# A change to a kernel

A Trainium2 kernel in Tile. Each change is traced through the code before it is run; then its result is given, and at the end why.

## The inputs

From the reference program:

~~~python
kernel_name = 'mk_sandwich_d1_jaxref_r4_2899e7'
_drawn_inputs = setup_inputs
def setup_inputs(seed: int=0):
    np.random.seed(seed)
    _w = jnp.asarray
    def _L0_attn_setup():
        import jax, jax.numpy as jnp
        import numpy as np
        B, S, DIM, HD = (64, 200, 256, 128)
        BASE = 10000.0
        def _rope(t, cos, sin):
            tr = t[..., 0::2]
            ti = t[..., 1::2]
            rr = tr * cos - ti * sin
            ri = tr * sin + ti * cos
            return jnp.stack([rr, ri], axis=-1).reshape(t.shape)
        key = jax.random.key(seed)
        ks = jax.random.split(key, 5)
        x = jax.random.normal(ks[0], (B, S, DIM), jnp.float32)
        si = DIM ** (-0.5)
        so = HD ** (-0.5)
        wq = jax.random.normal(ks[1], (HD, DIM), jnp.float32) * si
        wk = jax.random.normal(ks[2], (HD, DIM), jnp.float32) * si
        wv = jax.random.normal(ks[3], (HD, DIM), jnp.float32) * si
        wo = jax.random.normal(ks[4], (DIM, HD), jnp.float32) * so
        return {'x': x, 'wq': wq, 'wk': wk, 'wv': wv, 'wo': wo}
    _L0_attn_in = _L0_attn_setup()
    def _L0_ffn_setup():
        import jax, jax.numpy as jnp
        import numpy as np
        EPS = 1e-09
        RMS_EPS = 1e-06
        TOP_K = 2
        LOOPS = 2
        def _rmsnorm(x, w):
            var = jnp.mean(x * x, axis=-1, keepdims=True)
            return x * jax.lax.rsqrt(var + RMS_EPS) * w
        def _swiglu(x, w1, w3, w2):
            h = jax.nn.silu(x @ w1) * (x @ w3)
            return h @ w2
        key = jax.random.key(seed)
        ks = jax.random.split(key, 5)
        B, S, D, F, E = (4, 512, 256, 512, 8)
        z = jax.random.normal(ks[0], (B, S, D), dtype=jnp.float32)
        norm_w = jnp.ones((D,), dtype=jnp.float32)
        router_w = jax.random.normal(ks[1], (D, E), dtype=jnp.float32) * 0.02
        w1 = jax.random.normal(ks[2], (E, D, F), dtype=jnp.float32) * 0.02
        w3 = jax.random.normal(ks[3], (E, D, F), dtype=jnp.float32) * 0.02
        w2 = jax.random.normal(ks[4], (E, F, D), dtype=jnp.float32) * 0.02
        return {'z': z, 'norm_w': norm_w, 'router_w': router_w, 'w1': w1, 'w3': w3, 'w2': w2}
    _L0_ffn_in = _L0_ffn_setup()
    _d = {'L0_attn_x': _L0_attn_in['x'], 'L0_attn_wq': _L0_attn_in['wq'], 'L0_attn_wk': _L0_attn_in['wk'], 'L0_attn_wv': _L0_attn_in['wv'], 'L0_attn_wo': _L0_attn_in['wo'], 'L0_ffn_norm_w': _L0_ffn_in['norm_w'], 'L0_ffn_router_w': _L0_ffn_in['router_w'], 'L0_ffn_w1': _L0_ffn_in['w1'], 'L0_ffn_w3': _L0_ffn_in['w3'], 'L0_ffn_w2': _L0_ffn_in['w2']}
    _x0 = _d['L0_attn_x']
    _d['L0_attn_x'] = jax.random.normal(jax.random.fold_in(jax.random.key(seed), 1), (2, 2048, 256), dtype=_x0.dtype)
    del _x0
    return _d
def setup_inputs(seed=0):
    import zlib
    import numpy as np
    out = dict(_drawn_inputs(seed))
    spreads = {'L0_ffn_norm_w': (1.0, 0.6)}
    factors = {'L0_ffn_router_w': 4.253, 'L0_ffn_w1': 3.705, 'L0_ffn_w3': 3.655, 'L0_ffn_w2': 3.656}
    for name, (base, spread) in spreads.items():
        noise = np.random.default_rng([zlib.crc32(name.encode()), seed]).standard_normal(out[name].shape)
        drawn = base * np.exp(spread * noise) if base else spread * noise
        out[name] = jnp.asarray(drawn.astype(out[name].dtype))
    for name, factor in factors.items():
        out[name] = (out[name] * factor).astype(out[name].dtype)
    return out
~~~

## The kernel

This version passes the check below. Parts that the changes do not touch are left out, as marked.

~~~python
# ... lines 1 to 3 stand in the diff
import concourse.tile as tile
from concourse import mybir
from concourse._compat import with_exitstack
from concourse.masks import make_identity
F32 = mybir.dt.float32
I32 = mybir.dt.int32
AF = mybir.ActivationFunctionType
ALU = mybir.AluOpType
AX = mybir.AxisListType
PSUM = bass.MemoryType.PSUM
DRAM = bass.MemoryType.DRAM
P = 128
G = 4
LN_EPS = 1e-5
RMS_EPS = 1e-6
TOPK_EPS = 1e-9
LOOPS = 2
# ... lines 21 to 38 left out
):
    nc = tc.nc
    ctx.enter_context(tc.manual_schedule())
    B, S, D = x.shape
    HD = wq.shape[0]
    E, _, F = w1.shape
    ND = D // P
    NF = F // P
    TB = G * P
    NT = S // P
    NBS = S // TB
    NB = B * NBS
    SCALE = 1.0 / math.sqrt(HD)
    T = B * NT
    NX = TOP_K * T + E - 1
    SPLIT = NT + 2
    GROUPS = ((0, SPLIT), (SPLIT, T))
    NM = max(t1 - t0 for t0, t1 in GROUPS)
    FULL = TOP_K * SPLIT
# ... lines 58 to 65 stand in the diff
    left = dict(side="left")
    right = dict(side="right")
    const = ctx.enter_context(tc.tile_pool(name="const", bufs=1, **left))
    wpool = ctx.enter_context(tc.tile_pool(name="experts", bufs=1, **left))
    small = ctx.enter_context(tc.tile_pool(name="small", bufs=4, **left))
    dram = ctx.enter_context(tc.tile_pool(name="scratch", bufs=1, space=DRAM))
    bigs = [ctx.enter_context(ExitStack()) for _ in range(B)]
# ... lines 73 to 79 stand in the diff
    ident = const.tile([P, P], F32, name="ident")
    make_identity(nc, ident)
    neg_half = const.tile([P, NM], F32, name="neg_half")
    nc.gpsimd.memset(neg_half, -0.5)
    ones = const.tile([P, max(P, E * NM)], F32, name="ones")
    nc.gpsimd.memset(ones, 1.0)
    before = const.tile([P, P], F32, name="before")
    order = const.tile([P, E, NM], F32, name="order")
# ... lines 88 to 94 stand in the diff
            in_=ones[:, :P],
            pattern=[[1, P]],
            compare_op=ALU.is_gt,
            fill=0.0,
            base=0,
            channel_multiplier=-1,
        )
        for e in range(E):
            nc.gpsimd.memset(order[:, e, :], float(E - e))
            nc.gpsimd.memset(index[:, e : e + 1], float(e))
        for t in range(NM):
# ... lines 106 to 112 stand in the diff
    mvs = const.tile([P, 3, T, 2], F32, name="mvs")
# ... lines 114 to 120 stand in the diff
        n = dst.shape[1]
        v = small.tile([P, G], F32, tag="rs_v", name="rs_v")
        nc.vector.tensor_scalar_add(v[:, :n], src, eps)
        nc.gpsimd.tensor_tensor(dst, v[:, :n], neg_half[:, :n], ALU.pow)
    def ln_stats(src, n, kept=None):
        st = small.tile([P, G, 6], F32, tag="ln_st", name="ln_st")
        if kept is None:
            mv = small.tile([P, G, 2], F32, tag="ln_mv", name="ln_mv")
            rstd = small.tile([P, G], F32, tag="ln_rstd", name="ln_rstd")
        else:
            k, t0 = kept
            mv = mvs[:, k, t0 : t0 + n, :]
            rstd = rds[:, k, t0 : t0 + n]
        for t in range(n):
            nc.vector.bn_stats(st[:, t, :], src[:, t, :])
            nc.vector.bn_aggr(mv[:, t, :], st[:, t, :])
        rsqrt(rstd[:, :n], mv[:, :n, 1], LN_EPS)
        return mv, rstd
    def ln_bias(mv, rstd, n):
        nb = small.tile([P, G], F32, tag="ln_nb", name="ln_nb")
        nc.vector.scalar_tensor_tensor(
            nb[:, :n], mv[:, :n, 0], -1.0, rstd[:, :n], ALU.mult, ALU.mult
        )
        return nb
# ... lines 145 to 160 left out
    def load_blocks(dst, rows, i, n, engines=(nc.sync,) * 4):
# ... lines 162 to 175 left out
            in_=src.rearrange("p (a c d) -> p a c d", a=4, c=n),
        )
    cleared = {}
# ... lines 179 to 218 stand in the diff
            ts = slice(self.t0, self.t0 + n)
            def col(a):
                return a.rearrange("p (t o) -> p t o", o=1).to_broadcast(full)
            def one(tag):
                return rpool.tile([P, NM], F32, tag=tag, name=tag)[:, :n]
            def by_token(tag):
                t = rpool.tile([P, E, NM], F32, tag=tag, name=tag)
                return t.rearrange("p e t -> p (e t)")[:, : n * E].rearrange(
                    "p (t e) -> p t e", e=E
                )
            mx, my, m1 = (mvs[:, k, ts, 0] for k in range(3))
            rx, ry, r1 = (rds[:, k, ts] for k in range(3))
            sd, sh, ms = one("fl_sd"), one("fl_sh"), one("fl_ms")
            acc, tmp = by_token("cum"), by_token("pos")
            nc.vector.tensor_mul(ms, mvs[:, 2, ts, 1], r1)
# ... lines 234 to 297 stand in the diff
            full = [P, E, self.n]
            m = rpool.tile([P, 1, NM], F32, tag=f"{tag}_m", name=f"{tag}_m")[:, :, : self.n]
            km = rpool.tile([P, 1, NM], F32, tag="km", name="km")[:, :, : self.n]
# ... lines 301 to 309 stand in the diff
            full = [P, E, n]
            by_t = "p e t -> p t e"
            s = self.tile_("sco")
            m = rpool.tile([P, 1, NM], F32, tag="lgm", name="lgm")[:, :, :n]
# ... lines 314 to 346 stand in the diff
                cumf, ones[:, : E * n], pc[:, 1, :], 0.0, ALU.mult, ALU.add
            )
            posf = rpool.tile([P, E * NM], F32, tag="pos", name="pos")[:, : E * n]
# ... lines 350 to 362 stand in the diff
            if self.g == 0:
                nc.vector.tensor_scalar_add(rest, num, -float(P))
                nc.vector.tensor_tensor(
                    more, rest.to_broadcast(full), steps[:, :, :n], ALU.is_ge
                )
            else:
# ... lines 369 to 371 left out
                nc.vector.tensor_tensor(
                    more, rest.to_broadcast(full), steps[:, :, :n], ALU.is_gt
                )
            nc.vector.tensor_reduce(tiles[:, :, 0], more, AX.X, ALU.add)
# ... lines 376 to 382 stand in the diff
                    self.over, tiles, -float(P), num, ALU.mult, ALU.add
                )
                nc.vector.tensor_scalar_add(
# ... lines 386 to 393 left out
            else:
# ... lines 395 to 401 left out
                nc.vector.scalar_tensor_tensor(
                    off, shared, float(P), off, ALU.mult, ALU.add
                )
                nc.vector.tensor_scalar(thr, shared, float(P), float(P), ALU.mult, ALU.add)
# ... lines 406 to 418 stand in the diff
                pf = rpool.tile([P, NM], F32, tag="pf", name="pf")[:, :n]
                nc.vector.tensor_reduce(pf, oh.rearrange(by_t), AX.X, ALU.add)
# ... lines 421 to 426 stand in the diff
            w = hi - self.lo
            where = tiles_i[:, self.lo : hi, :]
# ... lines 429 to 433 left out
            else:
                nc.vector.tensor_scalar(
# ... lines 436 to 451 stand in the diff
                )
            nc.vector.tensor_tensor(
                past[:, :, :E],
                self.of,
# ... lines 456 to 476 stand in the diff
                    z[:, :D], z[:, :D], self.rms[:, t : t + 1], nw, ALU.mult, ALU.mult
                )
# ... lines 479 to 485 stand in the diff
                i = nc.gpsimd.indirect_dma_start(
                    out=xs_d[self.loop],
                    out_offset=bass.IndirectOffsetOnAxis(ap=self.rows[k][:, t : t + 1], axis=0),
# ... lines 489 to 491 left out
                nc.gpsimd.memset(small.tile([1, 1], F32, tag="gap", name="gap"), 0.0)
                for other in (f"rows{self.loop}0", f"rows{self.loop}1", f"tiles{self.loop}"):
                    tc.declare_no_dep(i.ins, group=other, reason="other rows")
                tc.add_to_no_dep_group(group, i.ins)
                for j in cleared[self.loop]:
# ... lines 497 to 555 stand in the diff
            self.turn = turns[loop][0 if i < WHOLE else 1]
            self.first = self.second = None
        def load(self, other, engine):
# ... lines 559 to 565 stand in the diff
            loads.append(
                engine.dma_start(
                    out=xw[:, :n, :],
                    in_=rows[self.i * P : (self.i + n) * P, D:].rearrange("(a p) d -> p a d", p=P),
                )
            )
            one = self.i + n <= WHOLE
            for i in loads:
                if one:
                    tc.declare_no_dep(i.ins, group=f"rows{self.loop}1", reason="other rows")
                    tc.add_to_no_dep_group(f"tiles{self.loop}", i.ins)
                for turn in turns[self.loop][: 1 if one else 2]:
                    assert len(turn.scattered) == TOP_K * turn.n
                    for j in turn.scattered:
                        after(i, j)
            for k, job in enumerate((self, other)[:n]):
                job.xb, job.xw = xb[:, k, :], xw[:, k, :]
        def turned(self):
# ... lines 584 to 600 stand in the diff
                self.turn.expert[0:1, self.i - self.turn.lo : self.i - self.turn.lo + 1], min_val=0, max_val=E - 1
            )
            p1 = ps_h.tile([P, F], F32, tag="p1", name="p1")
            p3 = ps_h.tile([P, F], F32, tag="p3", name="p3")
# ... lines 605 to 625 left out
        def hidden_back(self):
            gb = fp.tile([P, 2, F], F32, tag="gb", name="gb", bufs=2)
            w = F // 4
            for b in range(4):
                nc.sync.dma_start(
                    out=gb[32 * b : 32 * (b + 1)].rearrange("t k (a d) -> t (k a) d", d=w),
                    in_=self.gd[:, b * w : (b + 1) * w].rearrange("(a t) d -> t a d", t=32),
                )
            self.gb, self.second.gb = gb[:, 0, :], gb[:, 1, :]
        def turn_hidden(self):
            self.gT = fp.tile([P, NF, P], F32, tag="gT", name="gT", bufs=3)
            turn_blocks(self.gT, self.gb)
        def mix(self):
            py = ps_y.tile([P, Z], F32, tag="y", name="py")
            w = Z if self.loop < LOOPS - 1 else D
            for f in range(NF):
                o = 2 * A + f * Z
                nc.tensor.matmul(
                    py[:, :w],
                    lhsT=self.gT[:, f, :],
                    rhs=wall[:, bass.ds(self.e, 1), o : o + w].rearrange("p o d -> p (o d)"),
                    start=(f == 0),
# ... lines 648 to 671 stand in the diff
        jobs[m].second, jobs[m + 1].first = jobs[m + 1], jobs[m]
    def load(m, engine=nc.sync):
        if m < NJ and jobs[m].i % 2 == 0:
            jobs[m].load(jobs[m + 1] if jobs[m].i + 1 < NX else None, engine)
    loaded = 0
    hold = [
        bigs[b].enter_context(tc.tile_pool(name=f"seq{b}", bufs=1, **(left if b else right)))
# ... lines 679 to 682 left out
    with tc.tile_pool(name="proj1", bufs=1, **left) as p1, tc.tile_pool(
        name="proj", bufs=2, **left
    ) as pp, tc.tile_pool(name="proj_t", bufs=3, space=PSUM) as ps_t, tc.tile_pool(
# ... lines 686 to 844 left out
    QG = 2
# ... lines 846 to 848 left out
    with tc.tile_pool(name="prob", bufs=9, **left) as pprob, tc.tile_pool(
        name="probT", bufs=4, **left
    ) as ppt, tc.tile_pool(name="att", bufs=2, **left) as pa, tc.tile_pool(
        name="att_s", bufs=NKC + 1, space=PSUM
    ) as ps_s, tc.tile_pool(name="att_t", bufs=2, space=PSUM) as ps_t, tc.tile_pool(
        name="att_o", bufs=1, space=PSUM
    ) as ps_o:
        sc, nms, s4s, prs, pts, pos, ys = {}, {}, {}, {}, {}, {}, {}
# ... lines 857 to 865 stand in the diff
            yield
            wT = pw.tile([P, ND, NF, 4, 32], F32, tag="wT", name="wT")
# ... lines 868 to 873 left out
            ps = ps_t.tile([P, NF, E], F32, tag="tp", name="tp_e")
# ... lines 875 to 952 left out
        def leave(p):
# ... lines 954 to 964 left out
            for i in range(QG):
                py = ps_o.tile([P, D + E], F32, tag="po", name="py")
                nc.tensor.matmul(
                    py, lhsT=oT[:, i * P : (i + 1) * P], rhs=woT, start=True, stop=True
                )
# ... lines 970 to 977 stand in the diff
                ln_apply(y[:, i, :], y[:, i, :], mv, rstd, i)
            nc.gpsimd.tensor_tensor(xr, xr, y, ALU.add)
            yield
            nc.sync.dma_start(out=x1d[p], in_=xr)
            yield
            mv, rstd = ln_stats(xr, QG, (2, q0))
# ... lines 984 to 995 stand in the diff
                exponents(u - NKC)
            p, a = divmod(u - LEAD, NS)
            if 0 <= p < NP:
                transposes(p, a)
# ... lines 1000 to 1009 stand in the diff
                values(p - 1, NS - 1)
                leaving.append(leave(p - 1))
                next(leaving[-1])
                if p == NP // B:
                    bigs[0].close()
                    rpool = ctx.enter_context(tc.tile_pool(name="route", bufs=1, **right))
                    spool = ctx.enter_context(tc.tile_pool(name="rows", bufs=2, **right))
# ... lines 1017 to 1024 left out
            elif 0 <= p < E and a < NS - 3:
                next(extending)
            if a == 0 and 0 <= p < E:
# ... lines 1028 to 1035 stand in the diff
    ps_h = ctx.enter_context(tc.tile_pool(name="ffn_h", bufs=2, space=PSUM))
    ps_y = ctx.enter_context(tc.tile_pool(name="ffn_y", bufs=2, space=PSUM))
    ps_r = ctx.enter_context(tc.tile_pool(name="ffn_r", bufs=2, space=PSUM))
    credit = 0
    def advance(beside, size):
        nonlocal credit
        credit = min(credit, 0) + size
        while credit > 0:
            credit -= next(beside, credit)
    def slot(m, beside):
# ... lines 1046 to 1057 stand in the diff
            jobs[m + 1].turned()
        if m < NJ:
            jobs[m].hidden()
# ... lines 1061 to 1072 stand in the diff
    for m in range(NJ + LAG + 1):
        if m in plan:
            assert next(beside, None) is None
            beside = plan[m]
        if m + AHEAD in (WHOLE - WHOLE % 2, NX, NX + WHOLE - WHOLE % 2):
            for _ in beside:
# ... lines 1079 to 1086 stand in the diff
        np.arange(0, hd, 2, dtype=np.float32) / np.float32(hd)
    )
    ang = np.zeros((seq, hd // 2), np.float32)
# ... lines 1090 to 1111 left out
    _, seq, _ = inputs["L0_attn_x"].shape
    arrays["rope_cos"], arrays["rope_sin"] = _rope_tables(seq, inputs["L0_attn_wq"].shape[0])
    args = [
        nc.dram_tensor(name, a.shape, mybir.dt.from_np(a.dtype), kind="ExternalInput").ap()
# ... lines 1116 to 1124 left out
~~~

## The check

Each version is built for the chip and then run in the instruction-level simulator with its race detector on. The run must end, and the outputs must be finite and agree with the reference within bounds. A version can fail by a data race, a semaphore race, a deadlock, NaN or inf, wrong values, a read of memory that it has not written, or a refusal by the build. The simulator fills memory that was never written with NaN and refuses most reads of bytes that still belong to an earlier tile. Tile gives a tile its slot at its first write; tiles of one tag take their slots in the order in which the code first writes them, while other ready work may be reordered; a deadlock over slots is found when the kernel is built. The race detector takes semaphore waits and drains, with what follows from them, as order. Queue order serves between TensorE's matmuls and transposes, except in the row-tile case below; on another engine it does not order a compute instruction's write after an earlier compute instruction's read, whatever the distance. It also counts as data races, when nothing orders them, two engines on one PSUM bank and 32-partition quadrant, reads included; two matmuls from different row tiles of one tiling mode into one bank and quadrant; and two Pool instructions in which different Q7 cores both read or both write the same 16 partitions, the cores being counted from each operand's start partition. A wait on an engine's compute instruction covers its earlier compute instructions. Most reads of SBUF or PSUM bytes last written under another tensor's name are refused, padding included.

## Change 1, to the kernel above

~~~diff
--- before.py
+++ after.py
@@ -1,3 +1,4 @@
+import itertools
 import math
 from contextlib import ExitStack
 import concourse.bass as bass
@@ -58,8 +59,7 @@
     WHOLE = FULL - (E - 1)
     Z = D + E
     WE = 2 * ND * F + NF * Z
-    R = D + E + 4
-    C_W, C_ID = D, D + E
+    R = D + 2 * E
     xb = x.rearrange("b s d -> (b s) d").rearrange("(n t p) d -> n p t d", t=G, p=P)
     x2 = x.rearrange("b s d -> (b s) d").rearrange("(n t p) d -> n p t d", t=2, p=P)
     ob = out.rearrange("b s d -> (b s) d").rearrange("(n t p) d -> n p t d", t=2, p=P)
@@ -73,7 +73,11 @@
     x1d = [
         dram.tile([P, 2, D], F32, name=f"x1d{i}", tag=f"x1d{i}") for i in range(T // 2)
     ]
-    zd = dram.tile([T * P + P, Z], F32, name="zd", tag="zd")
+    zd = dram.tile([T * P, D], F32, name="zd", tag="zd")
+    given = [
+        dram.tile([(NX + 2 * T) * P, Z if l < LOOPS - 1 else D], F32, name=f"given{l}", tag=f"given{l}")
+        for l in range(LOOPS)
+    ]
     def zrows(i):
         return zd[2 * i * P : 2 * (i + 1) * P, :].rearrange("(t p) d -> p t d", p=P)
     xs_d = [dram.tile([NX * P, R], F32, name=f"xs{l}", tag=f"xs{l}") for l in range(LOOPS)]
@@ -88,7 +92,8 @@
     steps = const.tile([P, E, NM], F32, name="steps")
     tiles_i = const.tile([P, NX, E], F32, name="tiles_i")
     index = const.tile([P, E], F32, name="index")
-    token = const.tile([P, T], I32, name="token")
+    place = const.tile([P, T], F32, name="place")
+    spare = const.tile([P, NX], F32, name="spare")
     def constants():
         nc.gpsimd.affine_select(
             out=before,
@@ -106,7 +111,17 @@
             nc.gpsimd.memset(steps[:, :, t], float(t * P))
         for i in range(NX):
             nc.gpsimd.memset(tiles_i[:, i, :], float(i))
-        nc.gpsimd.iota(token, pattern=[[P, T]], base=0, channel_multiplier=1)
+        token = yw.rearrange("p t e -> p (t e)")[:, :T].bitcast(I32)
+        nc.gpsimd.iota(
+            token.rearrange("p (a b) -> p a b", b=2),
+            pattern=[[4 * P, T // 2], [P, 2]],
+            base=NX * P,
+            channel_multiplier=1,
+        )
+        nc.vector.tensor_copy(place, token)
+        rows = yw.rearrange("p t e -> p (t e)")[:, T : T + NX].bitcast(I32)
+        nc.gpsimd.iota(rows, pattern=[[P, NX]], base=0, channel_multiplier=1)
+        nc.vector.tensor_copy(spare, rows)
     nw = const.tile([P, D], F32, name="nw")
     csum = const.tile([P, E], F32, name="csum")
     woT = const.tile([P, D + E], F32, name="woT")
@@ -114,7 +129,7 @@
     rds = const.tile([P, 3, T], F32, name="rds")
     yw = const.tile([P, T, E], F32, name="yw")
     xw = const.tile([P, T, E], F32, name="xw")
-    raw = const.tile([P, T, E], F32, name="raw")
+    raw = yw
     wr = const.tile([P, ND, E], F32, name="wr")
     wall = wpool.tile([P, E, WE], F32, name="wall")
     def rsqrt(dst, src, eps):
@@ -179,40 +194,42 @@
     SYNC = mybir.DependencyInfo(mybir.DependencyClass.Sync, mybir.DependencyReason.DATA)
     def after(i, j):
         tc.add_manual_dep(i.ins, j.ins.name, SYNC, reason="rows by index")
-    SLOT, HALF, THIRD = 6, 3, 2
-    adds = []
+    SLOT, HALF = 12, 6
+    sent = [[] for _ in range(LOOPS)]
     class Turn:
         def __init__(self, loop, g, other=None):
             self.loop, self.g, self.other = loop, g, other
             self.t0, t1 = GROUPS[g]
             self.n = t1 - self.t0
             self.scattered = []
-        def start(self):
-            n = self.n
-            self.lg = rpool.tile([P, E, NM], F32, tag="lg", name="lg")[:, :, :n]
-            self.rms = rpool.tile([P, NM], F32, tag="rms", name="rms", bufs=2)[:, :n]
-            self.z = spool.tile([P, NM, R], F32, tag="z", name="z", bufs=1)[:, :n, :]
+            self.sorting = False
+        def touched(self):
+            return (FULL + E - 1 if self.g == 0 else NX) - 1
+        def rows_(self):
+            self.z = spool.tile([P, NM, R], F32, tag="z", name="z", bufs=1)[:, : self.n, :]
             self.loaded = 0
         def load(self):
             i = self.loaded
             if 2 * i < self.n:
-                w = Z if self.loop else D
-                j = nc.sync.dma_start(
-                    out=self.z[:, 2 * i : 2 * i + 2, :w],
-                    in_=zrows(self.t0 // 2 + i)[:, :, :w],
-                )
-                self.unordered(j, self.touched(0) if self.loop else None)
+                nc.sync.dma_start(
+                    out=self.z[:, 2 * i : 2 * i + 2, :D], in_=zrows(self.t0 // 2 + i)
+                )
                 self.loaded += 1
-        def unordered(self, i, done=None):
-            keep = [] if done is None else [adds[done]]
-            tc.declare_no_dep(i.ins, group="adds", keep=keep, reason="rows of the other group")
-            tc.add_to_no_dep_group("loads", i.ins)
-            if done is not None:
-                tc.add_manual_dep(
-                    i.ins, adds[done].name, SYNC, reason="the last addition to these rows"
-                )
-        def touched(self, loop):
-            return loop * NX + (FULL + E if self.g == 0 else NX) - 1
+        def load_given(self, loop, i, engine):
+            w = given[loop].shape[1]
+            y = fp.tile([P, 4, Z], F32, tag="given", name="given", bufs=3)[:, :, :w]
+            r = NX * P + 4 * P * (self.t0 // 2 + i)
+            j = engine.dma_start(
+                out=y, in_=given[loop][r : r + 4 * P, :].rearrange("(a p) d -> p a d", p=P)
+            )
+            tc.declare_no_dep(
+                j.ins,
+                group=f"sent{loop}",
+                keep=[k.ins for k in sent[loop][: self.touched() + 1]],
+                reason="rows of the other group",
+            )
+            tc.add_to_no_dep_group(f"taken{loop}", j.ins)
+            return y
         def first_logits(self):
             n = self.n
             full = [P, n, E]
@@ -234,64 +251,77 @@
             nc.vector.tensor_mul(ms, ms, r1)
             nc.vector.tensor_scalar_add(ms, ms, RMS_EPS)
             nc.gpsimd.tensor_tensor(self.rms, ms, neg_half[:, :n], ALU.pow)
+            yield 3
             nc.vector.scalar_tensor_tensor(
                 sd, mvs[:, 0, ts, 1], LN_EPS, rx, ALU.add, ALU.mult
             )
-            yield THIRD
             nc.vector.tensor_mul(sh, my, ry)
             nc.vector.tensor_tensor(sh, mx, sh, ALU.subtract)
             nc.vector.tensor_tensor(sh, sh, m1, ALU.subtract)
+            yield 3
             nc.vector.tensor_tensor(acc, xw[:, ts, :], col(sd), ALU.mult)
             nc.vector.tensor_tensor(tmp, yw[:, ts, :], col(ry), ALU.mult)
-            yield THIRD
+            yield 3
             nc.vector.tensor_add(acc, acc, tmp)
             nc.vector.tensor_tensor(
                 tmp, csum.rearrange("p (o e) -> p o e", o=1).to_broadcast(full), col(sh), ALU.mult
             )
+            yield 3
             nc.vector.tensor_add(acc, acc, tmp)
             nc.vector.tensor_tensor(raw[:, ts, :], acc, col(r1), ALU.mult)
+            yield HALF
             nc.vector.tensor_tensor(
                 self.lg.rearrange("p e t -> p t e"), raw[:, ts, :], col(self.rms), ALU.mult
             )
+            yield 2
         def logits(self):
             n = self.n
-            for _ in range(3):
+            last = self.loop - 1
+            for _ in range(n // 2):
                 self.load()
+                yield SLOT
+            nc.vector.tensor_copy(self.z[:, :, D:Z], raw[:, self.t0 : self.t0 + n, :])
+            y = {i: self.load_given(last, i, nc.sync) for i in range(2)}
             yield SLOT
-            for i in range(n // 2):
-                self.load()
-                sq = rpool.tile([P, D], F32, tag="sq", name="sq")
-                nc.scalar.activation(
-                    sq, self.z[:, 2 * i, :D], AF.Square, accum_out=self.rms[:, 2 * i : 2 * i + 1]
-                )
-                sq = rpool.tile([P, D], F32, tag="sq2", name="sq2")
-                nc.vector.tensor_tensor_reduce(
-                    out=sq,
-                    in0=self.z[:, 2 * i + 1, :D],
-                    in1=self.z[:, 2 * i + 1, :D],
-                    op0=ALU.mult,
-                    op1=ALU.add,
-                    scale=1.0,
-                    scalar=0.0,
-                    accum_out=self.rms[:, 2 * i + 1 : 2 * i + 2],
-                )
-                yield THIRD
             ms = rpool.tile([P, NM], F32, tag="fl_ms", name="ms")[:, :n]
-            nc.vector.tensor_scalar(ms, self.rms, 1.0 / D, RMS_EPS, ALU.mult, ALU.add)
-            nc.gpsimd.tensor_tensor(self.rms, ms, neg_half[:, :n], ALU.pow)
-            acc = rpool.tile([P, E, NM], F32, tag="pos", name="acc").rearrange(
-                "p e t -> p (e t)"
-            )[:, : n * E].rearrange("p (t e) -> p t e", e=E)
-            nc.vector.tensor_add(
-                acc, self.z[:, :, D:Z], raw[:, self.t0 : self.t0 + n, :]
-            )
-            yield THIRD
+            done = 0
+            for i in range(n // 2 + 4):
+                if i - 4 >= 0 and ((i - 4) % 3 == 2 or i - 4 == n // 2 - 1):
+                    part = slice(done, 2 * (i - 3))
+                    done = part.stop
+                    w = part.stop - part.start
+                    nc.vector.tensor_scalar(
+                        ms[:, part], self.rms[:, part], 1.0 / D, RMS_EPS, ALU.mult, ALU.add
+                    )
+                    nc.gpsimd.tensor_tensor(
+                        self.rms[:, part], ms[:, part], neg_half[:, :w], ALU.pow
+                    )
+                if 0 <= i - 2 < n // 2:
+                    for t in range(2 * i - 4, 2 * i - 2):
+                        sq = rpool.tile([P, D], F32, tag="sq", name="sq")
+                        nc.scalar.activation(
+                            sq, self.z[:, t, :D], AF.Square, accum_out=self.rms[:, t : t + 1]
+                        )
+                    nc.sync.dma_start(
+                        out=zrows(self.t0 // 2 + i - 2), in_=self.z[:, 2 * i - 4 : 2 * i - 2, :D]
+                    )
+                if 0 <= i - 1 < n // 2:
+                    z = self.z[:, 2 * i - 2 : 2 * i, :Z]
+                    nc.gpsimd.tensor_tensor(z, z, y.pop(i - 1)[:, 2:, :], ALU.add)
+                if i < n // 2:
+                    z = self.z[:, 2 * i : 2 * i + 2, :Z]
+                    nc.vector.tensor_tensor(z, z, y[i][:, :2, :], ALU.add)
+                    if i + 2 < n // 2:
+                        y[i + 2] = self.load_given(last, i + 2, nc.sync)
+                yield 4
+            yield 4
             nc.vector.tensor_tensor(
                 self.lg.rearrange("p e t -> p t e"),
-                acc,
+                self.z[:, :, D:Z],
                 self.rms.rearrange("p (t o) -> p t o", o=1).to_broadcast([P, n, E]),
                 ALU.mult,
             )
+            yield 2
         def tile_(self, tag):
             return rpool.tile([P, E, NM], F32, tag=tag, name=tag)[:, :, : self.n]
         def first_of_largest(self, s, tag):
@@ -301,9 +331,11 @@
             oh = self.tile_(f"{tag}_oh")
             nc.vector.tensor_reduce(m[:, 0, :], s.rearrange("p e t -> p t e"), AX.X, ALU.max)
             nc.vector.tensor_tensor(oh, s, m.to_broadcast(full), ALU.is_equal)
+            yield 3
             nc.vector.tensor_mul(oh, oh, order[:, :, : self.n])
             nc.vector.tensor_reduce(km[:, 0, :], oh.rearrange("p e t -> p t e"), AX.X, ALU.max)
             nc.vector.tensor_tensor(oh, oh, km.to_broadcast(full), ALU.is_equal)
+            yield 4
             return m, oh
         def route(self, pool, tag):
             n = self.n
@@ -314,33 +346,43 @@
             nc.vector.tensor_reduce(m[:, 0, :], self.lg.rearrange(by_t), AX.X, ALU.max)
             nc.vector.tensor_tensor(s, self.lg, m.to_broadcast(full), ALU.subtract)
             nc.scalar.activation(s, s, AF.Exp)
-            yield THIRD
+            yield HALF
             nc.vector.tensor_reduce(m[:, 0, :], s.rearrange(by_t), AX.X, ALU.add)
             nc.vector.reciprocal(m, m)
             nc.vector.tensor_tensor(s, s, m.to_broadcast(full), ALU.mult)
-            m1, oh1 = self.first_of_largest(s, "t1")
-            yield THIRD
+            yield 4
+            m1, oh1 = yield from self.first_of_largest(s, "t1")
             s2 = self.tile_("sco2")
             nc.vector.scalar_tensor_tensor(s2, oh1, -2.0, s, ALU.mult, ALU.add)
-            m2, oh2 = self.first_of_largest(s2, "t2")
+            m2, oh2 = yield from self.first_of_largest(s2, "t2")
             ch = rpool.tile([P, E * NM], F32, tag="ch", name="ch")[:, : E * n]
             nc.vector.tensor_add(ch.rearrange("p (e t) -> p e t", e=E), oh1, oh2)
-            yield THIRD
-            pc = pool.tile([P, 2, E * NM], F32, tag=tag, name="pc")[:, :, : E * n]
-            nc.tensor.matmul(pc[:, 0, :], lhsT=before, rhs=ch, start=True, stop=True)
-            nc.tensor.matmul(pc[:, 1, :], lhsT=ones[:, :P], rhs=ch, start=True, stop=True)
             den = rpool.tile([P, 1, NM], F32, tag="den", name="den")[:, :, :n]
             nc.vector.tensor_add(den, m1, m2)
             nc.vector.tensor_scalar_add(den, den, TOPK_EPS)
             nc.vector.reciprocal(den, den)
+            yield HALF
+            pc = pool.tile([P, 2, E * NM], F32, tag=tag, name="pc")[:, :, : E * n]
+            nc.tensor.matmul(pc[:, 0, :], lhsT=before, rhs=ch, start=True, stop=True)
+            nc.tensor.matmul(pc[:, 1, :], lhsT=ones[:, :P], rhs=ch, start=True, stop=True)
             nc.vector.tensor_tensor(s, s, ch.rearrange("p (e t) -> p e t", e=E), ALU.mult)
             nc.vector.tensor_tensor(
-                self.z[:, :, D:Z],
+                self.z[:, :, D : D + E],
                 s.rearrange(by_t),
                 den.rearrange("p o t -> p t o").to_broadcast([P, n, E]),
                 ALU.mult,
             )
-            yield THIRD
+            nc.vector.scalar_tensor_tensor(
+                self.z[:, :, D + E :],
+                oh2.rearrange(by_t),
+                float(2 * P),
+                place[:, self.t0 : self.t0 + n]
+                .rearrange("p (t o) -> p t o", o=1)
+                .to_broadcast([P, n, E]),
+                ALU.mult,
+                ALU.add,
+            )
+            yield HALF
             cumf = rpool.tile([P, E * NM], F32, tag="cum", name="cum")[:, : E * n]
             cum = cumf.rearrange("p (e t) -> p e t", e=E)
             nc.vector.tensor_tensor_scan(
@@ -350,13 +392,14 @@
             pos = posf.rearrange("p (e t) -> p e t", e=E)
             nc.vector.tensor_tensor(posf, cumf, pc[:, 1, :], ALU.subtract)
             nc.vector.tensor_tensor(posf, posf, pc[:, 0, :], ALU.add)
+            yield 4
             def small_(tag):
                 return rpool.tile([P, E, 1], F32, tag=tag, name=tag)
             first, num = small_("first"), small_("num")
             nc.vector.memset(first[:, 0:1, 0], 0.0)
             nc.vector.tensor_copy(first[:, 1:, 0], cum[:, : E - 1, n - 1])
             nc.vector.tensor_tensor(num[:, :, 0], cum[:, :, n - 1], first[:, :, 0], ALU.subtract)
-            yield THIRD
+            yield 4
             more, tiles = self.tile_("sco2"), small_("tiles")
             end, off, thr, to = small_("end"), small_("off"), small_("thr"), small_("to")
             rest = small_("rest")
@@ -376,7 +419,7 @@
             nc.vector.tensor_tensor_scan(
                 end[:, :, 0], ones[:, :E], tiles[:, :, 0], 0.0, ALU.mult, ALU.add
             )
-            yield THIRD
+            yield 4
             if self.g == 0:
                 self.over, self.shared = small_("over"), small_("shared")
                 nc.vector.scalar_tensor_tensor(
@@ -406,13 +449,13 @@
                 nc.vector.tensor_tensor(to, end, tiles, ALU.subtract)
                 nc.vector.tensor_scalar_mul(to, to, float(P))
             nc.vector.tensor_tensor(to, to, thr, ALU.subtract)
-            yield THIRD
+            yield 4
             ge = self.tile_("cum")
             nc.vector.tensor_tensor(pos, pos, off.to_broadcast(full), ALU.add)
             nc.vector.tensor_tensor(ge, pos, thr.to_broadcast(full), ALU.is_ge)
             nc.vector.tensor_tensor(ge, ge, to.to_broadcast(full), ALU.mult)
             nc.vector.tensor_add(pos, pos, ge)
-            yield THIRD
+            yield 4
             self.rows = []
             for k, oh in enumerate((oh1, oh2)):
                 nc.vector.tensor_mul(oh, oh, pos)
@@ -421,6 +464,7 @@
                 pi = rpool.tile([P, NM], I32, tag=f"row{k}", name=f"row{k}", bufs=2)
                 nc.vector.tensor_copy(pi[:, :n], pf)
                 self.rows.append(pi)
+                yield 4
             self.end = end
         def tables(self):
             self.lo, hi = (0, FULL) if self.g == 0 else (WHOLE, NX)
@@ -436,16 +480,16 @@
                     past[:, :, 0:1], where[:, :, 0:1], self.other.shared[:, E - 1], None, ALU.is_gt
                 )
             nc.vector.tensor_tensor(past[:, :, 1:], where, spread_(self.end), ALU.is_ge)
-            yield THIRD
+            yield 4
             self.of = rpool.tile([P, w, E], F32, tag=f"of{self.g}", name="of")
             nc.vector.tensor_tensor(self.of, past[:, :, :E], past[:, :, 1:], ALU.subtract)
-            yield THIRD
+            yield 4
             if self.g == 1:
                 nc.vector.tensor_tensor(
                     past[:, :, :E], where, spread_(self.other.shared), ALU.is_equal
                 )
                 nc.vector.tensor_add(self.of, self.of, past[:, :, :E])
-                yield THIRD
+                yield 4
                 both = FULL - WHOLE
                 nc.vector.tensor_add(
                     self.of[:, :both], self.of[:, :both], self.other.of[:, WHOLE:]
@@ -456,21 +500,15 @@
                 index.rearrange("p (o e) -> p o e", o=1).to_broadcast([P, w, E]),
                 ALU.mult,
             )
-            yield THIRD
+            yield 4
             ef = rpool.tile([P, NX], F32, tag="ef", name="ef")[:, :w]
             nc.vector.tensor_reduce(ef, past[:, :, :E], AX.X, ALU.add)
             self.expert = rpool.tile([P, w], I32, tag=f"expert{self.g}", name="expert")
             nc.vector.tensor_copy(self.expert, ef)
-            yield THIRD
+            yield 4
         def sort(self):
-            nc.vector.tensor_copy(
-                self.z[:, :, Z:].bitcast(I32),
-                token[:, self.t0 : self.t0 + self.n]
-                .rearrange("p (t o) -> p t o", o=1)
-                .to_broadcast([P, self.n, R - Z]),
-            )
             tables = self.tables()
-            yield THIRD
+            self.sorting = True
             for t in range(self.n):
                 z = self.z[:, t, :]
                 nc.vector.scalar_tensor_tensor(
@@ -479,7 +517,7 @@
                 self.scatter(t, z)
                 next(tables, None)
                 yield HALF
-            assert next(tables, True)
+            assert next(tables, None) is None
         def scatter(self, t, row):
             group = f"rows{self.loop}{self.g}"
             for k in range(2):
@@ -497,59 +535,103 @@
                     after(i, j)
                 self.scattered.append(i)
         def before(self, pool, tag):
-            self.start()
+            n = self.n
+            self.rows_()
+            self.lg = rpool.tile([P, E, NM], F32, tag="lg", name="lg")[:, :, :n]
+            self.rms = rpool.tile([P, NM], F32, tag="rms", name="rms", bufs=2)[:, :n]
             if self.loop == 0:
-                for part in self.first_logits():
-                    self.load()
-                    self.load()
-                    yield part
+                yield from self.first_logits()
             else:
                 yield from self.logits()
             for part in self.route(pool, tag):
                 self.load()
                 yield part
             yield from self.sort()
+        def out_(self, i, z, x1, mv, rstd, engine):
+            nb = ln_bias(mv, rstd, 2)
+            to = self.z[:, 2 * i : 2 * i + 2, :D]
+            for t in range(2):
+                nc.scalar.activation(
+                    to[:, t, :],
+                    z[:, t, :],
+                    AF.Identity,
+                    bias=nb[:, t : t + 1],
+                    scale=rstd[:, t : t + 1],
+                )
+            yield
+            nc.vector.tensor_tensor(to, to, x1, ALU.add)
+            yield
+            engine.dma_start(out=ob[self.t0 // 2 + i], in_=to)
+            yield
+        def load_x1(self, i):
+            x1 = fp.tile([P, 2, D], F32, tag="x1", name="x1", bufs=5)
+            nc.scalar.dma_start(out=x1, in_=x1d[self.t0 // 2 + i])
+            return x1
         def finish(self):
-            work = {}
             n = self.n // 2
-            for i in range(n + 6):
-                j = i - 5
-                if j >= 0 and j in work:
-                    nc.scalar.dma_start(out=ob[self.t0 // 2 + j], in_=work.pop(j)[0])
-                j = i - 4
-                if j >= 0 and j in work:
-                    z, x1, mv, rstd = work[j]
-                    nc.vector.tensor_tensor(z, z, x1, ALU.add)
-                j = i - 3
-                if j in work:
-                    z, x1, mv, rstd = work[j]
-                    nb = ln_bias(mv, rstd, 2)
-                    for t in range(2):
-                        nc.scalar.activation(
-                            z[:, t, :],
-                            z[:, t, :],
-                            AF.Identity,
-                            bias=nb[:, t : t + 1],
-                            scale=rstd[:, t : t + 1],
+            y, x1, ends = {}, {}, []
+            for h in range(2 * n + 8):
+                for end in list(ends):
+                    if next(end, True):
+                        ends.remove(end)
+                i, odd = divmod(h - 4, 2)
+                if not odd and 0 <= i < n:
+                    z = self.z[:, 2 * i : 2 * i + 2, :D]
+                    ends.append(
+                        self.out_(i, z, x1.pop(i), *ln_stats(z, 2), nc.scalar)
+                    )
+                i, odd = divmod(h - 3, 2)
+                if not odd and 0 <= i < n:
+                    z = self.z[:, 2 * i : 2 * i + 2, :D]
+                    nc.gpsimd.tensor_tensor(z, z, y.pop(i)[:, 2:, :], ALU.add)
+                i, odd = divmod(h - 2, 2)
+                if not odd and 0 <= i < n:
+                    z = self.z[:, 2 * i : 2 * i + 2, :D]
+                    nc.vector.tensor_tensor(z, z, y[i][:, :2, :], ALU.add)
+                    x1[i] = self.load_x1(i)
+                i, odd = divmod(h, 2)
+                if not odd and i < n:
+                    y[i] = self.load_given(LOOPS - 1, i, nc.sync)
+                yield HALF
+            assert not ends
+        def fetch(self):
+            self.rows_()
+            for _ in range(self.n // 2):
+                self.load()
+                yield SLOT
+        def last(self):
+            n = self.n // 2
+            y, x1, got, ends = {}, {}, {}, []
+            engines = (nc.sync, nc.scalar)
+            for i in range(n + 7):
+                for end in list(ends):
+                    if next(end, True):
+                        ends.remove(end)
+                if i - 2 in got:
+                    z = got.pop(i - 2)
+                    ends.append(
+                        self.out_(i - 2, z, x1.pop(i - 2), *ln_stats(z, 2), engines[i % 2])
+                    )
+                if i - 1 in y:
+                    ps = ps_h.tile([P, 2, D], F32, tag=("p1", "p3")[i % 2], name="sum")
+                    parts = y.pop(i - 1)
+                    z = self.z[:, 2 * i - 2 : 2 * i, :D]
+                    for k, part in enumerate((z, parts[:, :2, :], parts[:, 2:, :])):
+                        nc.tensor.matmul(
+                            ps, lhsT=ident, rhs=part, start=(k == 0), stop=(k == 2)
                         )
-                j = i - 2
-                if j in work:
-                    work[j] = (*work[j], *ln_stats(work[j][0], 2))
+                    got[i - 1] = ps
                 if i < n:
-                    z = fp.tile([P, 2, D], F32, tag="zf", name="zf", bufs=6)
-                    j = nc.sync.dma_start(out=z, in_=zrows(self.t0 // 2 + i)[:, :, :D])
-                    self.unordered(j, self.touched(LOOPS - 1))
-                    x1 = fp.tile([P, 2, D], F32, tag="x1", name="x1", bufs=5)
-                    nc.scalar.dma_start(out=x1, in_=x1d[self.t0 // 2 + i])
-                    work[i] = z, x1
-                yield SLOT
+                    y[i] = self.load_given(LOOPS - 1, i, engines[i % 2])
+                    x1[i] = self.load_x1(i)
+            assert not ends
     turns = []
     for loop in range(LOOPS):
         first = Turn(loop, 0)
         turns.append((first, Turn(loop, 1, first)))
     A = ND * F
     AHEAD = 3
-    LAG = 5
+    LAG = 4
     class Job:
         def __init__(self, loop, i):
             self.loop, self.i = loop, i
@@ -559,7 +641,7 @@
             n = 1 if other is None else 2
             rows = xs_d[self.loop]
             xb = spool.tile([P, 2, D], F32, tag="xb", name="xb", bufs=3)
-            xw = spool.tile([P, 2, R - D], F32, tag="xw", name="xw", bufs=9)
+            xw = spool.tile([P, 2, R - D], F32, tag="xw", name="xw", bufs=5)
             loads = load_blocks(
                 xb[:, :n, :].rearrange("p a d -> p (a d)"), rows, self.i, n, (engine,) * 4
             )
@@ -584,17 +666,20 @@
             self.xT = fp.tile([P, ND, P], F32, tag="xT", name="xT", bufs=4)
             turn_blocks(self.xT, self.xb)
         def weights(self):
-            self.w = small.tile([P, 1], F32, tag="w", name="w", bufs=4)
-            pick = small.tile([P, E], F32, tag="pick", name="pick")
-            nc.vector.tensor_tensor_reduce(
-                out=pick,
-                in0=self.xw[:, :E],
-                in1=self.turn.of[:, self.i - self.turn.lo, :],
-                op0=ALU.mult,
-                op1=ALU.add,
-                scale=1.0,
-                scalar=0.0,
-                accum_out=self.w,
+            turn = self.turn
+            of = turn.of[:, self.i - turn.lo : self.i - turn.lo + 1, :]
+            pick = small.tile([P, 2, E], F32, tag="pick", name="pick")
+            nc.vector.tensor_tensor(
+                pick,
+                self.xw.rearrange("p (k e) -> p k e", k=2),
+                of.to_broadcast([P, 2, E]),
+                ALU.mult,
+            )
+            self.w = small.tile([P, 2], F32, tag="w", name="w")
+            nc.vector.tensor_reduce(self.w, pick, AX.X, ALU.add)
+            self.to = small.tile([P, 1], I32, tag="to", name="to", bufs=6)
+            nc.vector.tensor_tensor(
+                self.to, self.w[:, 1:], spare[:, self.i : self.i + 1], ALU.max
             )
         def hidden(self):
             self.e = nc.tensor.value_load(
@@ -648,24 +733,21 @@
                     stop=(f == NF - 1),
                 )
             self.py = py[:, :w]
-        def add(self):
-            y = fp.tile([P, Z], F32, tag="y", name="y", bufs=5)
+        def give(self):
             w = self.py.shape[1]
-            if w < Z:
-                nc.gpsimd.memset(y[:, w:], 0.0)
-            nc.scalar.mul(y[:, :w], self.py, self.w)
+            y = fp.tile([P, Z], F32, tag="y", name="y", bufs=4)[:, :w]
+            nc.scalar.mul(y, self.py, self.w[:, :1])
             i = nc.gpsimd.indirect_dma_start(
-                out=zd,
-                out_offset=bass.IndirectOffsetOnAxis(
-                    ap=self.xw[:, E : E + 1].bitcast(I32), axis=0
-                ),
+                out=given[self.loop],
+                out_offset=bass.IndirectOffsetOnAxis(ap=self.to, axis=0),
                 in_=y,
                 in_offset=None,
-                compute_op=ALU.add,
-            )
-            tc.declare_no_dep(i.ins, group="loads", reason="rows that no tile adds to until then")
-            tc.add_to_no_dep_group("adds", i.ins)
-            adds.append(i.ins)
+            )
+            nc.gpsimd.memset(small.tile([1, 1], F32, tag="gap", name="gap"), 0.0)
+            for other in (f"sent{self.loop}", f"taken{self.loop}"):
+                tc.declare_no_dep(i.ins, group=other, reason="other rows")
+            tc.add_to_no_dep_group(f"sent{self.loop}", i.ins)
+            sent[self.loop].append(i)
     jobs = [Job(l, i) for l in range(LOOPS) for i in range(NX)]
     NJ = len(jobs)
     for m in range(0, NJ, 2):
@@ -857,9 +939,6 @@
         pw = bigs[0].enter_context(tc.tile_pool(name="turned", bufs=1, **right))
         zero = pa.tile([P, 1, R], F32, name="zero", bufs=1)
         nc.vector.memset(zero, 0.0)
-        nc.gpsimd.iota(
-            zero[:, :, C_ID].bitcast(I32), pattern=[[0, 1]], base=T * P, channel_multiplier=1
-        )
         def extend(e):
             wb = pw.tile([P, NF, D], F32, tag="wb", name="wb")
             load_blocks(wb.rearrange("p a d -> p (a d)"), w2[e], 0, NF)
@@ -970,8 +1049,7 @@
                 nc.scalar.mul(y[:, i, :], py, rs[:, i : i + 1])
                 yield
             nc.vector.tensor_copy(yw[:, q0 : q0 + QG, :], y[:, :, D:])
-            nc.gpsimd.memset(y[:, :, D:], 0.0)
-            rows, y = y, y[:, :, :D]
+            y = y[:, :, :D]
             mv, rstd = ln_stats(y, QG, (1, q0))
             yield
             for i in range(QG):
@@ -984,12 +1062,13 @@
             yield
             for i in range(QG):
                 ln_apply(y[:, i, :], xr[:, i, :], mv, rstd, i)
-            nc.sync.dma_start(out=zrows(p), in_=rows)
+            nc.sync.dma_start(out=zrows(p), in_=y)
             yield
         WHEN = {3: (0, 1), 4: (2, 3), 5: (4,), 6: (5,), 7: (6,)}
         leaving = []
         rpool = spool = None
         first = turns[0][0].before(ps_t, "tp")
+        credit = 0
         ROUTED = SPLIT // QG
         for u in range(NS * (NP + 1) + LEAD + 2):
             if 0 <= u - NKC < NS * NP:
@@ -1000,10 +1079,16 @@
             for gen in list(leaving):
                 if next(gen, True):
                     leaving.remove(gen)
-            if (p, a) >= (ROUTED + 1, 1) and next(first, None) is None:
-                if loaded < 6:
-                    load(loaded)
-                    loaded += 1
+            if (p, a) >= (ROUTED + 1, 1):
+                credit = min(credit, 0) + (HALF if turns[0][0].sorting else 4)
+                while credit > 0:
+                    took = next(first, None)
+                    if took is None:
+                        if loaded < 6:
+                            load(loaded)
+                            loaded += 1
+                        break
+                    credit -= took
             if u < NS * NP:
                 score(u)
             if a == 0 and 0 < p <= NP:
@@ -1028,8 +1113,6 @@
                 l, half = divmod(p, E // LOOPS)
                 w = -(-NX // (E // LOOPS))
                 clear(l, half * w, min(NX, (half + 1) * w))
-                if p == 0:
-                    nc.sync.dma_start(out=zd[T * P :, :], in_=zero[:, 0, :Z])
         assert not leaving and next(first, None) is None and loaded == 6
     bigs[1].close()
     fp = ctx.enter_context(tc.tile_pool(name="ffn", bufs=2, **right))
@@ -1046,12 +1129,10 @@
         if 0 <= m - 1 < NJ:
             jobs[m - 1].gate()
         if 0 <= m - LAG - 1:
-            jobs[m - LAG - 1].add()
+            jobs[m - LAG - 1].give()
         advance(beside, HALF)
-        if 0 <= m - 3 < NJ and (m - 3) % 2 == 0:
-            jobs[m - 3].hidden_back()
-        if 0 <= m - 4 < NJ:
-            jobs[m - 4].turn_hidden()
+        if 0 <= m - LAG < NJ:
+            jobs[m - LAG].turn_hidden()
         if m + AHEAD >= loaded:
             load(m + AHEAD)
         if m + 1 < NJ:
@@ -1061,12 +1142,18 @@
         if 0 <= m - LAG < NJ:
             jobs[m - LAG].weights()
             jobs[m - LAG].mix()
+        if m % 2 == 0 and 0 <= m - 2 < NJ:
+            jobs[m - 2].hidden_back()
         advance(beside, HALF)
+    (a0, b0), (a1, b1) = turns
+    begin = LAG + 2
     plan = {
-        0: turns[0][1].before(ps_r, "r"),
-        turns[1][0].touched(0) + LAG + 2: turns[1][0].before(ps_r, "r"),
-        turns[1][1].touched(0) + LAG + 2: turns[1][1].before(ps_r, "r"),
-        turns[1][0].touched(1) + LAG + 2: turns[1][0].finish(),
+        0: b0.before(ps_r, "r"),
+        a0.touched() + begin - a1.n // 2: a1.before(ps_r, "r"),
+        NX - 1 + begin - b1.n // 2: b1.before(ps_r, "r"),
+        NX + a1.touched() + begin - a1.n // 2: itertools.chain(
+            a1.fetch(), a1.finish(), b1.fetch()
+        ),
     }
     beside = iter(())
     jobs[0].turned()
@@ -1079,8 +1166,7 @@
                 pass
         slot(m, beside)
     assert next(beside, None) is None
-    for _ in turns[1][1].finish():
-        pass
+    b1.last()
 def _rope_tables(seq, hd):
     import numpy as np
     inv_freq = np.float32(1.0) / np.float32(10000.0) ** (
~~~

### Trace

1. Hunks in order.
- Import `itertools`.
- `R` goes from 268 to 272.
- `zd` becomes `[T*P, D]`; new DRAM tiles `given0` (width 264) and `given1` (width 256), each `(NX+2T)*P` rows.
- `token` is replaced by fp32 `place` and `spare`, built by `iota` into I32 views of `yw`.
- `raw = yw`.
- `SLOT, HALF = 12, 6`; new `sent`, `touched()`, `rows_`, `load_given` (tag `given`, bufs 3); `load` moves D columns only.
- `first_logits`, `first_of_largest`, `route` and `tables` get new yields; `route` writes `z[:, :, D+E:]`.
- `logits` adds the `given` rows into `z` and stores to `zd`.
- `sort` drops the token copy.
- `out_`, `fetch`, `last` are new and `finish` is rewritten; `last` uses PSUM tags `p1`, `p3`.
- `LAG` goes from 5 to 4; `xw` bufs from 9 to 5; `weights` builds `w` and `to`; `give` scatters without add.
- The `iota` in `zero`, the `y` memset and the `zd` tail clear are removed; credit pacing and a new `plan`.

2. Numbers. NT=16, T=32, E=8, NX=71, SPLIT=18, group sizes 18 and 14, FULL=36, WHOLE=29, NJ=142. `touched()` is 42 for group 0 and 70 for group 1. The old value was 43; group 0 owns 36 tiles plus at most 7 overflow tiles, indices 0..42, so the new count fits. The placement lines 386-401 are left out.

3. Addresses. `place[p,t] = 9088 + 512*(t//2) + 128*(t%2) + p`; the second choice adds 256. The largest is 9088+7680+128+256+127 = 17279, below 135*128 = 17280. `load_given` reads 512 rows from `9088 + 512*(t0//2+i)`: blocks 0-1 are first choices, blocks 2-3 second choices, matching `[:, :2]` and `[:, 2:]`. Every token has two routed rows, so each row read is written once. Padding rows carry zeros from `zero`, so `max(0, spare)` sends them to the unique row `i*128+p` below 9088. A real row has id at least 9088, above every `spare` value (at most 9087).

4. Does `self.to` (I32) as the output of a VectorE `max` on fp32 inputs hold? The values are exact below 2^24 and the output is in SBUF. The passing `tensor_copy(pi, pf)` converts likewise, but it is a different instruction; the Trainium skill does not say that this form is refused. `of` must be one-hot for the id sum; the weight sum already needed exactly that, since a doubled entry would have doubled `w`.

5. Alias `raw = yw`. Per group, `tmp` reads `yw[:, ts]` before `raw[:, ts]` is written, both under the name `yw`, and Tile orders them. The `iota` scratch covers flat columns 0..102 of 256 and is copied out in `constants()`. That function refers to `yw`, defined later but bound by call time; the call site is left out.

6. Plan timing. `give` of job j is traced in slot j+5, before `advance`. Plan keys: 0; 42+6-9 = 39; 70+6-7 = 69; 71+42+6-9 = 110. `a1.logits` spends 9 slots on loads (39..47): each `yield SLOT` drives credit from 6 to -6, and the second `advance` returns it to 0. The first `load_given` falls in slot 48, after give 42 in slot 47. For `b1` it falls in slot 76, after give 70 in slot 75. `finish` starts at 119, after give 113 in slot 118. So `keep` holds all 43 or 71 scatters.

7. Does each generator end before the next key? `b0.before` costs 20 (`first_logits`) + 64 (`route`: 6+4+7+7+6+6+4+4+4+4+4+8) + 84 (sort) = 168, 14 slots; it is also drained at m+3 = 28. `a1.before`: slots 39..47, one slot for `yield SLOT`, 13*4+4+2 = 58, route 64, sort 108, total 230 or about 19 slots, ending near 68 with the drain at m+3 = 71. `b1.before` starts at 69 and drains by m = 96. The last chain costs 9 + 13 (26 halves) + 7 = 29 slots, 110..138, inside 147.

8. Attention pacing. `first` must finish and `loaded` reach 6. NP=16, ROUTED=9. The pre-sort cost is 84 at 4 per step, 21 steps; sort takes 18 steps; six loads take 6; about 46 in all. `WHEN` and `a < NS-3` suggest NS=8, but NS is left out. With 8, steps run from (10,1) to about (17,1), some 57. The old code needed about 14+19+6. The assertion is forecast to hold.

9. The single `z` slot. In group 0 of loop 0, `first_logits` no longer loads; `route` calls `self.load()` before each yield is passed on. The write `z[:, :, D:D+E]` comes after the seventh yield; `route` yields 14 times, at least 9 loads, all before `sort`. Order of `z` tiles: a0, b0, a1, b1, a1 (fetch), b1 (fetch). Each earlier tile's last readers are its scatters or output stores, which wait on nothing later. `b1.fetch` waits for the stores of `finish`, traced earlier.

10. Tag `given`, bufs 3, in `logits`. At trip i, `y[i-1]` is read last by GpSimd, then `y[i+2]` is allocated; live are i, i+1, i+2, three slots. In `finish` y[i] lives h=2i..2i+3, two at once. In `last` two at once. `x1` (5): in `last` allocated at trip i, read at i+4 before allocation i+4, at most 4 live. `ln_mv` and `ln_rstd` (bufs 4) are read one step later.

11. Job slots. `hidden_back` of pair m-2 runs at even m; `turn_hidden` reads `gb` in slots m+2 and m+3; the second later allocation comes at m+4, so bufs 2 suffices. The last pair, 140, runs at m = 142. The `gate` of job m-1 is traced at the top of slot m. `xw` pair j loads at j-3, last read at j+5; pair j+10 loads at j+7. `to` and `w` live one slot.

12. Races on `given`. Scatters after index 42 write group 1 or spare rows only, so the no-dep against `taken` is sound. Loads keep their edges to the first 43 scatters. The `zd` stores in `logits` and the reloads in `fetch` are ordinary tracked accesses. `sort` overwrites `z[:, :D]` after the store, a tracked write after read. Columns `Z:R` of `z` are written by `route` before any scatter.

13. `last`. Output `[P,2,256]` fp32 is 2 KiB, one bank; three matmuls with `start` on the first only. `z` as `rhs` has a strided middle dim inside the partition, with 512 columns. `bn_stats` (VectorE) then activation (ScalarE) read one bank; the activation needs `nb` from VectorE, which follows the stats. Tags alternate, two bufs each; tile i-1 is written at trip i, last read at trip i+2. `out_` overwrites `z` after the matmul read, tracked.

14. Space. Added, among others: `given` 3*4224 = 12672 B and `z` 288 B. Removed: `zf` 12288, `x1` unchanged, one `y` 1056, `sq2` 1024, `raw` 1024. Net is lower.

15. Values. Loop-1 logits use `raw + given[D:Z]`, as before. The final sum is `zd` (updated) plus both `given1` parts.

16. No fault is established. The riskiest accesses are the `load_given` reads against the unordered scatters, closed by `keep=[... sent[loop][: self.touched() + 1]]` with the timing of step 6; the attention assertion rests on unseen NS. The forecast is a pass.

Verdict before the run: it passes the check (chance of passing: 66 in 100).

### Result

The version passed the check. It also gave the right result on a Trainium2 chip.

## Why change 1 passed

A near version failed with a data race:

~~~text
RaceCondition: Single-core race (core 0)
WRITE(given0_85) without proper synchronization with prior op WRITE(given0_85) that updates DMASW3_49 to 224, but this WRITE only waited on DMASW3_49 >= 208. Both are SDMA packets (numbered per (queue, engine) ring, over the whole run, in the order their producers registered them): prior is packets on SWDGE queue 0 (qPoolDynamic) engines 8,9,10,11,12,13,14,15 (#107 on engine 0); current is packets on SWDGE queue 0 (qPoolDynamic) engines 8,9,10,11,12,13,14,15 (#110 on engine 0): the two DMAs spray these bytes over their engines differently (or the simulator does not know which engine moves whic [cut]
[cut]
~~~

From that version to this one (the hunks that bear on the fault; one other is left out):

~~~diff
--- before.py
+++ after.py
@@ -76,5 +76,5 @@
     zd = dram.tile([T * P, D], F32, name="zd", tag="zd")
     given = [
-        dram.tile([1 + 2 * T * P, Z if l < LOOPS - 1 else D], F32, name=f"given{l}", tag=f"given{l}")
+        dram.tile([(NX + 2 * T) * P, Z if l < LOOPS - 1 else D], F32, name=f"given{l}", tag=f"given{l}")
         for l in range(LOOPS)
     ]
@@ -94,4 +94,5 @@
     index = const.tile([P, E], F32, name="index")
     place = const.tile([P, T], F32, name="place")
+    spare = const.tile([P, NX], F32, name="spare")
     def constants():
         nc.gpsimd.affine_select(
@@ -115,8 +116,11 @@
             token.rearrange("p (a b) -> p a b", b=2),
             pattern=[[4 * P, T // 2], [P, 2]],
-            base=1,
+            base=NX * P,
             channel_multiplier=1,
         )
         nc.vector.tensor_copy(place, token)
+        rows = yw.rearrange("p t e -> p (t e)")[:, T : T + NX].bitcast(I32)
+        nc.gpsimd.iota(rows, pattern=[[P, NX]], base=0, channel_multiplier=1)
+        nc.vector.tensor_copy(spare, rows)
     nw = const.tile([P, D], F32, name="nw")
     csum = const.tile([P, E], F32, name="csum")
@@ -215,12 +219,15 @@
             w = given[loop].shape[1]
             y = fp.tile([P, 4, Z], F32, tag="given", name="given", bufs=3)[:, :, :w]
-            r = 1 + 4 * P * (self.t0 // 2 + i)
+            r = NX * P + 4 * P * (self.t0 // 2 + i)
             j = engine.dma_start(
                 out=y, in_=given[loop][r : r + 4 * P, :].rearrange("(a p) d -> p a d", p=P)
             )
-            tc.declare_no_dep(j.ins, group=f"sent{loop}", reason="rows of the other group")
+            tc.declare_no_dep(
+                j.ins,
+                group=f"sent{loop}",
+                keep=[k.ins for k in sent[loop][: self.touched() + 1]],
+                reason="rows of the other group",
+            )
             tc.add_to_no_dep_group(f"taken{loop}", j.ins)
-            for k in sent[loop][: self.touched() + 1]:
-                after(j, k)
             return y
         def first_logits(self):
@@ -672,5 +679,7 @@
             nc.vector.tensor_reduce(self.w, pick, AX.X, ALU.add)
             self.to = small.tile([P, 1], I32, tag="to", name="to", bufs=6)
-            nc.vector.tensor_copy(self.to, self.w[:, 1:])
+            nc.vector.tensor_tensor(
+                self.to, self.w[:, 1:], spare[:, self.i : self.i + 1], ALU.max
+            )
         def hidden(self):
             self.e = nc.tensor.value_load(
~~~

The weak place is `give`. Its scatters are declared free of one another, `tc.declare_no_dep(i.ins, group=other, reason="other rows")` over `sent{loop}`, so no two that nothing else orders may write the same row of `given`. The Trainium skill, DMA: Bandwidth & Descriptors, states that two DMAs are ordered only by a wait on the first one's completion, not by a shared queue.

Routed rows are distinct through `place`, ids 9088 to 17279. Padding rows carry id 0 from `zero`. The line `self.to, self.w[:, 1:], spare[:, self.i : self.i + 1], ALU.max` sends each to its own row `i*128+p`, at most 9087, and `base=NX * P` keeps real ids above that.

The near version copied the id unchanged, `tensor_copy(self.to, self.w[:, 1:])`, with `base=1` and one extra row, so every job's padding went to row 0. The message shows two SWDGE writes to `given0_85`, the later waiting for 208 where the earlier completes at 224, one DMA short. It names no row; by the ids above, row 0 is the only row that two jobs share. Its loads began at `r = 1 + ...`, so row 0 was never read; harm on the chip is not run.

Before this change, padding rows were shared across jobs too, but the additions were not declared independent of each other.

The trace in hindsight. Step 3 decided it: padding goes to "the unique row `i*128+p` below 9088". Step 16 ranked the `load_given` reads as riskiest, while the near version broke between two scatters, a pair that step 12 did not take up.

Step 9 is false in "`route` yields 14 times": the printed lines give 15, still above the 9 loads needed. Step 8 is false in "The old code needed about 14+19+6": the removed lines give 2 yields in `first_logits` and 8 in `route`, so 10+19+6. Step 10 counts two `given` tiles at once in `last`; in code order `y.pop(i - 1)` is read before `y[i]` is loaded, so there is one. Neither slip changes the forecast.

Steps 2 and 12 rested on the left-out placement lines, step 5 on the left-out call of `constants()`, step 8 on a guessed NS. The result settles these for the tested inputs, and settles step 4: the I32 output of `max` was built and gave right values.

To carry over. When indirect scatters into one DRAM tensor are declared independent, check that every destination index, those of padding rows included, is unique across all of them.
